# DLRM tower: how many transposed feature banks the tensor engine waits for before the pairwise dot products

A Trainium2 kernel in raw Bass, reviewed for correctness before it was run.

## The reference

~~~python
import numpy as np
import jax
import jax.numpy as jnp
def _softmax(x, axis=-1):
    return jax.nn.softmax(x, axis=axis)
def _gelu(x):
    return jax.nn.gelu(x, approximate=True)
def _silu(x):
    return jax.nn.silu(x)
def _sigmoid(x):
    return jax.nn.sigmoid(x)
def _layernorm(x, axis=-1, eps=1e-05):
    m = jnp.mean(x, axis=axis, keepdims=True)
    v = jnp.var(x, axis=axis, keepdims=True)
    return (x - m) / jnp.sqrt(v + eps)
def _scatter_add(tgt, idx, src, axis=0):
    return tgt.at[idx].add(src)
def _segment_sum(src, seg, n):
    return jax.ops.segment_sum(src, seg, n)
kernel_name = 'mk_dlrm_tower_d1_rec_r8_a28f98'
def setup_inputs(seed: int=0):
    np.random.seed(seed)
    _w = jnp.asarray
    def _rec_inputs():
        import jax
        import jax.numpy as jnp
        _tk = jax.random.key(seed)
        ids = jnp.stack([jax.random.randint(jax.random.fold_in(_tk, 200 + f), (512,), 0, v, jnp.int32) for f, v in enumerate([125000, 1000, 1250, 1250, 1250, 1250, 12500, 1000, 12500, 12500, 12500, 12500, 1000, 1250, 1250, 12500, 12500, 1000, 1000, 12500, 1250, 1250, 1000, 1000, 1250, 1250])], axis=1)
        tbl_0 = 0.05 * jax.random.normal(jax.random.fold_in(_tk, 500 + 0), (125000, 128), jnp.float32)
        tbl_1 = 0.05 * jax.random.normal(jax.random.fold_in(_tk, 500 + 1), (1000, 128), jnp.float32)
        tbl_2 = 0.05 * jax.random.normal(jax.random.fold_in(_tk, 500 + 2), (1250, 128), jnp.float32)
        tbl_3 = 0.05 * jax.random.normal(jax.random.fold_in(_tk, 500 + 3), (1250, 128), jnp.float32)
        tbl_4 = 0.05 * jax.random.normal(jax.random.fold_in(_tk, 500 + 4), (1250, 128), jnp.float32)
        tbl_5 = 0.05 * jax.random.normal(jax.random.fold_in(_tk, 500 + 5), (1250, 128), jnp.float32)
        tbl_6 = 0.05 * jax.random.normal(jax.random.fold_in(_tk, 500 + 6), (12500, 128), jnp.float32)
        tbl_7 = 0.05 * jax.random.normal(jax.random.fold_in(_tk, 500 + 7), (1000, 128), jnp.float32)
        tbl_8 = 0.05 * jax.random.normal(jax.random.fold_in(_tk, 500 + 8), (12500, 128), jnp.float32)
        tbl_9 = 0.05 * jax.random.normal(jax.random.fold_in(_tk, 500 + 9), (12500, 128), jnp.float32)
        tbl_10 = 0.05 * jax.random.normal(jax.random.fold_in(_tk, 500 + 10), (12500, 128), jnp.float32)
        tbl_11 = 0.05 * jax.random.normal(jax.random.fold_in(_tk, 500 + 11), (12500, 128), jnp.float32)
        tbl_12 = 0.05 * jax.random.normal(jax.random.fold_in(_tk, 500 + 12), (1000, 128), jnp.float32)
        tbl_13 = 0.05 * jax.random.normal(jax.random.fold_in(_tk, 500 + 13), (1250, 128), jnp.float32)
        tbl_14 = 0.05 * jax.random.normal(jax.random.fold_in(_tk, 500 + 14), (1250, 128), jnp.float32)
        tbl_15 = 0.05 * jax.random.normal(jax.random.fold_in(_tk, 500 + 15), (12500, 128), jnp.float32)
        tbl_16 = 0.05 * jax.random.normal(jax.random.fold_in(_tk, 500 + 16), (12500, 128), jnp.float32)
        tbl_17 = 0.05 * jax.random.normal(jax.random.fold_in(_tk, 500 + 17), (1000, 128), jnp.float32)
        tbl_18 = 0.05 * jax.random.normal(jax.random.fold_in(_tk, 500 + 18), (1000, 128), jnp.float32)
        tbl_19 = 0.05 * jax.random.normal(jax.random.fold_in(_tk, 500 + 19), (12500, 128), jnp.float32)
        tbl_20 = 0.05 * jax.random.normal(jax.random.fold_in(_tk, 500 + 20), (1250, 128), jnp.float32)
        tbl_21 = 0.05 * jax.random.normal(jax.random.fold_in(_tk, 500 + 21), (1250, 128), jnp.float32)
        tbl_22 = 0.05 * jax.random.normal(jax.random.fold_in(_tk, 500 + 22), (1000, 128), jnp.float32)
        tbl_23 = 0.05 * jax.random.normal(jax.random.fold_in(_tk, 500 + 23), (1000, 128), jnp.float32)
        tbl_24 = 0.05 * jax.random.normal(jax.random.fold_in(_tk, 500 + 24), (1250, 128), jnp.float32)
        tbl_25 = 0.05 * jax.random.normal(jax.random.fold_in(_tk, 500 + 25), (1250, 128), jnp.float32)
        _rk = jax.random.fold_in(_tk, 7)
        r_dense_x = -0.000514642 + 1.00011 * jax.random.normal(jax.random.fold_in(_rk, 101), (512, 128), jnp.float32)
        W_top1 = 0.0456912 * jax.random.normal(jax.random.fold_in(_tk, 801), (479, 512), jnp.float32)
        W_top2 = 0.0441942 * jax.random.normal(jax.random.fold_in(_tk, 802), (512, 256), jnp.float32)
        W_top3 = 0.0625 * jax.random.normal(jax.random.fold_in(_tk, 803), (256, 1), jnp.float32)
        b_top1 = jnp.zeros((512,), jnp.float32)
        b_top2 = jnp.zeros((256,), jnp.float32)
        return (r_dense_x, ids, tbl_0, tbl_1, tbl_2, tbl_3, tbl_4, tbl_5, tbl_6, tbl_7, tbl_8, tbl_9, tbl_10, tbl_11, tbl_12, tbl_13, tbl_14, tbl_15, tbl_16, tbl_17, tbl_18, tbl_19, tbl_20, tbl_21, tbl_22, tbl_23, tbl_24, tbl_25, W_top1, b_top1, W_top2, b_top2, W_top3)
    r_dense_x, ids, tbl_0, tbl_1, tbl_2, tbl_3, tbl_4, tbl_5, tbl_6, tbl_7, tbl_8, tbl_9, tbl_10, tbl_11, tbl_12, tbl_13, tbl_14, tbl_15, tbl_16, tbl_17, tbl_18, tbl_19, tbl_20, tbl_21, tbl_22, tbl_23, tbl_24, tbl_25, W_top1, b_top1, W_top2, b_top2, W_top3 = _rec_inputs()
    def _L0_rec_setup():
        import jax, jax.numpy as jnp
        import numpy as np
        F = 26
        D = 128
        B = 2048
        _TRIU_I, _TRIU_J = np.triu_indices(F + 1, k=1)
        _TRIU_I = jnp.asarray(_TRIU_I)
        _TRIU_J = jnp.asarray(_TRIU_J)
        key = jax.random.key(seed)
        k1, k2 = jax.random.split(key)
        sparse_x = jax.random.normal(k1, (B, F, D), dtype=jnp.float32)
        dense_x = jax.random.normal(k2, (B, D), dtype=jnp.float32)
        return {'sparse_x': sparse_x, 'dense_x': dense_x}
    _L0_rec_all = _L0_rec_setup()
    _L0_rec_in = {k: v for k, v in _L0_rec_all.items() if k in ()}
    del _L0_rec_all
    return {'r_dense_x': r_dense_x, 'ids': ids, 'tbl_0': tbl_0, 'tbl_1': tbl_1, 'tbl_2': tbl_2, 'tbl_3': tbl_3, 'tbl_4': tbl_4, 'tbl_5': tbl_5, 'tbl_6': tbl_6, 'tbl_7': tbl_7, 'tbl_8': tbl_8, 'tbl_9': tbl_9, 'tbl_10': tbl_10, 'tbl_11': tbl_11, 'tbl_12': tbl_12, 'tbl_13': tbl_13, 'tbl_14': tbl_14, 'tbl_15': tbl_15, 'tbl_16': tbl_16, 'tbl_17': tbl_17, 'tbl_18': tbl_18, 'tbl_19': tbl_19, 'tbl_20': tbl_20, 'tbl_21': tbl_21, 'tbl_22': tbl_22, 'tbl_23': tbl_23, 'tbl_24': tbl_24, 'tbl_25': tbl_25, 'W_top1': W_top1, 'b_top1': b_top1, 'W_top2': W_top2, 'b_top2': b_top2, 'W_top3': W_top3}
def reference(r_dense_x, ids, tbl_0, tbl_1, tbl_2, tbl_3, tbl_4, tbl_5, tbl_6, tbl_7, tbl_8, tbl_9, tbl_10, tbl_11, tbl_12, tbl_13, tbl_14, tbl_15, tbl_16, tbl_17, tbl_18, tbl_19, tbl_20, tbl_21, tbl_22, tbl_23, tbl_24, tbl_25, W_top1, b_top1, W_top2, b_top2, W_top3):
    import jax
    import jax.numpy as jnp
    def _L0_rec_ref(sparse_x, dense_x):
        import jax, jax.numpy as jnp
        import numpy as np
        F = 26
        D = 128
        B = 2048
        _TRIU_I, _TRIU_J = np.triu_indices(F + 1, k=1)
        _TRIU_I = jnp.asarray(_TRIU_I)
        _TRIU_J = jnp.asarray(_TRIU_J)
        combined = jnp.concatenate([sparse_x, dense_x[:, None, :]], axis=1)
        interact = jnp.einsum('bfd,bgd->bfg', combined, combined)
        return interact[:, _TRIU_I, _TRIU_J]
    e = jnp.stack([tbl_0[ids[:, 0]], tbl_1[ids[:, 1]], tbl_2[ids[:, 2]], tbl_3[ids[:, 3]], tbl_4[ids[:, 4]], tbl_5[ids[:, 5]], tbl_6[ids[:, 6]], tbl_7[ids[:, 7]], tbl_8[ids[:, 8]], tbl_9[ids[:, 9]], tbl_10[ids[:, 10]], tbl_11[ids[:, 11]], tbl_12[ids[:, 12]], tbl_13[ids[:, 13]], tbl_14[ids[:, 14]], tbl_15[ids[:, 15]], tbl_16[ids[:, 16]], tbl_17[ids[:, 17]], tbl_18[ids[:, 18]], tbl_19[ids[:, 19]], tbl_20[ids[:, 20]], tbl_21[ids[:, 21]], tbl_22[ids[:, 22]], tbl_23[ids[:, 23]], tbl_24[ids[:, 24]], tbl_25[ids[:, 25]]], axis=1)
    z = _L0_rec_ref(e, r_dense_x)
    z = z.reshape(z.shape[0], -1)
    h = jnp.concatenate([z, r_dense_x], axis=1)
    h = jnp.maximum(h @ W_top1 + b_top1, 0.0)
    h = jnp.maximum(h @ W_top2 + b_top2, 0.0)
    y = h @ W_top3
    return y
_drawn_inputs = setup_inputs
def setup_inputs(seed=0):
    import zlib
    import numpy as np
    out = dict(_drawn_inputs(seed))
    spreads = {'b_top1': (0.0, 0.1), 'b_top2': (0.0, 0.1)}
    factors = {}
    for name, (base, spread) in spreads.items():
        noise = np.random.default_rng([zlib.crc32(name.encode()), seed]).standard_normal(out[name].shape)
        drawn = base * np.exp(spread * noise) if base else spread * noise
        out[name] = jnp.asarray(drawn.astype(out[name].dtype))
    for name, factor in factors.items():
        out[name] = (out[name] * factor).astype(out[name].dtype)
    return out
~~~

## The kernel before

This version read memory that it had not written, or went out of bounds:

~~~text
RuntimeError: Attempt to read data for sbuf tensor combined_t (id: 14) accessed memory that's partially uninitialized
~~~

~~~python
import concourse.bass as bass
from concourse import mybir
from contextlib import ExitStack
B, D, P = 512, 128, 128
TILES = B // P
FEATURES = 26
DENSE = FEATURES
SLOTS = FEATURES + 1
PAIRS = SLOTS * (SLOTS - 1) // 2
H1, H2 = 512, 256
ROWS = [125000, 1000, 1250, 1250, 1250, 1250, 12500, 1000, 12500, 12500, 12500, 12500, 1000,
        1250, 1250, 12500, 12500, 1000, 1000, 12500, 1250, 1250, 1000, 1000, 1250, 1250]
ONE_HOT = [1, 7, 12, 17, 18, 22, 23, 2]
GATHERED = [f for f in range(FEATURES) if f not in ONE_HOT]
ORDER = GATHERED + ONE_HOT + [DENSE]
N_HOT, N_GATHERED = len(ONE_HOT), len(GATHERED)
ROW_PARTS = 125
CHUNKS = [ROWS[f] // ROW_PARTS for f in ONE_HOT]
MAX_CHUNKS = max(CHUNKS)
QUAD = 32
QUADS = P // QUAD
COLS = SLOTS - 1
QCOLS = -(-COLS // QUADS)
BANK = 512
GROUP = 4
BANK_GROUPS = 4
DOT_BANKS = QUAD // BANK_GROUPS
HOT_RING, TABLE_RING, IDB_RING, W_RING, GATHER_RING = 8, 2, 3, 2, 2
W_CHUNKS = QCOLS + 1
def quad_cols(q):
    return min(QCOLS, COLS - q * QCOLS)
def plan():
    banks = [(t, s) for t in range(TILES) for s in range(0, N_GATHERED, GROUP)]
    steps = []
    for i in range(N_HOT):
        steps += [("hot", i), ("weights", i)]
        if i >= 1:
            steps.append(("transpose", *banks.pop(0)))
    for c in range(N_HOT, W_CHUNKS):
        steps.append(("weights", c))
    for t in range(TILES):
        while banks and banks[0][0] == t:
            steps.append(("transpose", *banks.pop(0)))
        steps.append(("dots", t))
        if banks:
            steps.append(("transpose", *banks.pop(0)))
        steps += [("layer1", t), ("layer2", t)]
    return steps
def dlrm_kernel(nc, ids, hot_ids, dense_t, tables, w_pairs, w_dense, w2, b2, w3, out):
    f32, f32r, i32 = mybir.dt.float32, mybir.dt.float32r, mybir.dt.int32
    ALU, ACT = mybir.AluOpType, mybir.ActivationFunctionType
    STEPS = plan()
    with ExitStack() as ctx:
        def sb(name, shape, dt=f32):
            return ctx.enter_context(nc.sbuf_tensor(name, shape, dt))
        def pb(name):
            return ctx.enter_context(nc.psum_tensor(name, [P, BANK], f32))
        def sem(name):
            return ctx.enter_context(nc.semaphore(name))
        idx = sb("idx", [P, TILES * FEATURES], i32)
        n_raw, n_dots = TABLE_RING * MAX_CHUNKS * D, QUADS * COLS * QUAD
        shared = sb("shared", [P, max(n_raw + IDB_RING * B, n_dots)])
        table_raw = shared[0:ROW_PARTS, 0:n_raw].rearrange("p (r n) -> p r n", r=TABLE_RING)
        hot_ids_b = shared[0:ROW_PARTS, n_raw:n_raw + IDB_RING * B].bitcast(i32).rearrange(
            "p (r b) -> p r b", r=IDB_RING)
        dots = shared[:, 0:n_dots].rearrange("p (j g k) -> p j g k", j=QUADS, g=COLS)
        row_numbers = {c: sb(f"row_numbers{c}", [ROW_PARTS, c]) for c in sorted(set(CHUNKS))}
        table_hi = sb("table_hi", [ROW_PARTS, TABLE_RING, MAX_CHUNKS * D], f32r)
        table_lo = sb("table_lo", [ROW_PARTS, TABLE_RING, MAX_CHUNKS * D], f32r)
        one_hot = sb("one_hot", [ROW_PARTS, HOT_RING, B], f32r)
        gathered = sb("gathered", [P, GATHER_RING, N_GATHERED, D])
        combined_t = sb("combined_t", [P, TILES, QUAD, QUADS, QUAD])
        x_t = sb("x_t", [P, B])
        x_hi = sb("x_hi", [P, B], f32r)
        x_lo = sb("x_lo", [P, B], f32r)
        pairs = sb("pairs", [P, 2, QUADS, QCOLS, QUAD])
        pairs_hi = sb("pairs_hi", [P, QCOLS, P], f32r)
        pairs_lo = sb("pairs_lo", [P, QCOLS, P], f32r)
        w1_raw = sb("w1_raw", [P, W_RING, H1])
        w1_hi = sb("w1_hi", [P, W_CHUNKS, H1], f32r)
        w1_lo = sb("w1_lo", [P, W_CHUNKS, H1], f32r)
        w2_sb = sb("w2_sb", [P, H1 // P, H2])
        b2_b = sb("b2_b", [P, H2])
        w3_b = sb("w3_b", [P, H2])
        h1 = sb("h1", [P, H1])
        h1_t = sb("h1_t", [P, H1])
        h2 = sb("h2", [P, H2])
        h2_w3 = sb("h2_w3", [P, H2])
        y = sb("y", [P, TILES])
        ident = sb("ident", [P, P])
        slot_banks = [pb(f"slot_bank{i}") for i in range(2)]
        dot_banks = [pb(f"dot_bank{i}") for i in range(3)]
        h_bank = pb("h_bank")
        ht_bank = pb("ht_bank")
        ids_in, x_in, w2_in, b2_in, w3_in = (sem(n) for n in ("ids_in", "x_in", "w2_in", "b2_in", "w3_in"))
        hot_ids_in = [sem(f"hot_ids_in{i}") for i in range(IDB_RING)]
        table_in = [sem(f"table_in{i}") for i in range(TABLE_RING)]
        w1_in = [sem(f"w1_in{i}") for i in range(W_RING)]
        n_banks = -(-N_GATHERED // GROUP)
        rows_in = [[sem(f"rows_in{r}_{g}") for g in range(n_banks)] for r in range(GATHER_RING)]
        shuffled = [sem(f"shuffled{i}") for i in range(2)]
        y_out = sem("y_out")
        ident_zero, ident_done, rows_numbered = sem("ident_zero"), sem("ident_done"), sem("rows_numbered")
        pads_done = sem("pads_done")
        table_hi_done, table_lo_done = sem("table_hi_done"), sem("table_lo_done")
        hot_built, hot_used = sem("hot_built"), sem("hot_used")
        transposed, slot_bank_free = sem("transposed"), sem("slot_bank_free")
        x_hi_done, x_lo_done, x_slot_done = sem("x_hi_done"), sem("x_lo_done"), sem("x_slot_done")
        w1_hi_done, w1_lo_done = sem("w1_hi_done"), sem("w1_lo_done")
        dot_bank_full = sem("dot_bank_full")
        dots_even, dots_odd = sem("dots_even"), sem("dots_odd")
        pairs_hi_done, pairs_lo_done = sem("pairs_hi_done"), sem("pairs_lo_done")
        h1_full, h1_done, h1t_full, h1t_done = sem("h1_full"), sem("h1_done"), sem("h1t_full"), sem("h1t_done")
        h2_full, h2_done, h2_relu, y_done = sem("h2_full"), sem("h2_done"), sem("h2_relu"), sem("y_done")
        block = ctx.enter_context(nc.Block())
        def hot_slot(i):
            return combined_t[:, :, :, :, i].rearrange("p t k j -> p t j k")
        def by_batch(ap):
            return ap.rearrange("p (t j k) -> p t j k", t=TILES, j=QUADS)
        bank_no, banks_by_tile, k = {}, {}, 0
        for step in STEPS:
            if step[0] in ("hot", "transpose"):
                bank_no[step] = k
                k += 1
                if step[0] == "transpose":
                    banks_by_tile[step[1]] = k
        hot_before = [sum(CHUNKS[:i]) for i in range(N_HOT + 1)]
        DOT_RING = len(dot_banks)
        def dots_emptied(eng, n):
            eng.wait_ge(dots_even, (n + 1) // 2)
            if n >= 2:
                eng.wait_ge(dots_odd, n // 2)
        @block.sync
        def _(sp):
            sp.dma_start(idx[:], ids).then_inc(ids_in, 16)
            def load_hot(i):
                if i >= IDB_RING:
                    sp.wait_ge(hot_built, hot_before[i - IDB_RING + 1])
                sp.dma_start(hot_ids_b[:, i % IDB_RING, :],
                             hot_ids[i:i + 1, :].partition_broadcast(ROW_PARTS).rearrange("p o b -> p (o b)")
                             ).then_inc(hot_ids_in[i % IDB_RING], 16)
                if i >= TABLE_RING:
                    sp.wait_ge(table_lo_done, i - TABLE_RING + 1)
                n = CHUNKS[i] * D
                src = tables[ONE_HOT[i]].rearrange("(p c) d -> p (c d)", p=ROW_PARTS)
                for lo, hi in ((0, 112), (112, ROW_PARTS)):
                    sp.dma_start(table_raw[lo:hi, i % TABLE_RING, 0:n], src[lo:hi, :]
                                 ).then_inc(table_in[i % TABLE_RING], 16)
            def load_w1(c):
                if c >= W_RING:
                    sp.wait_ge(w1_lo_done, c - W_RING + 1)
                src = w_pairs[:, c * H1:(c + 1) * H1] if c < QCOLS else w_dense
                sp.dma_start(w1_raw[:, c % W_RING, :], src).then_inc(w1_in[c % W_RING], 16)
            for i in range(TABLE_RING):
                load_hot(i)
            sp.dma_start(x_t[:], dense_t).then_inc(x_in, 16)
            load_w1(0)
            load_w1(1)
            for i in range(TABLE_RING, N_HOT):
                load_hot(i)
                if i < W_CHUNKS:
                    load_w1(i)
            for c in range(N_HOT, W_CHUNKS):
                load_w1(c)
            sp.dma_start(w2_sb[:], w2.rearrange("(c p) n -> p c n", p=P)).then_inc(w2_in, 16)
            sp.dma_start(b2_b[:], b2.partition_broadcast(P).rearrange("p o n -> p (o n)")).then_inc(b2_in, 16)
            sp.dma_start(w3_b[:], w3.partition_broadcast(P).rearrange("p o n -> p (o n)")).then_inc(w3_in, 16)
            for t in range(TILES):
                dots_emptied(sp, DOT_BANKS * (t + 1))
                if t == 0:
                    sp.wait_ge(pads_done, 3)
                if t >= 2:
                    sp.wait_ge(pairs_hi_done, t - 1)
                    sp.wait_ge(pairs_lo_done, t - 1)
                for j in range(QUADS):
                    for q in range(QUADS):
                        n = quad_cols(q)
                        sp.dma_start(pairs[q * QUAD:q * QUAD + SLOTS, t % 2, j, 0:n, :],
                                     dots[j * QUAD:j * QUAD + SLOTS, j, q * QCOLS:q * QCOLS + n, :]
                                     ).then_inc(shuffled[t % 2], 16)
                if t >= 1:
                    sp.wait_ge(y_done, t)
                    sp.dma_start(out[(t - 1) * P:t * P, :], y[:, t - 1:t]).then_inc(y_out, 16)
            sp.wait_ge(y_done, TILES)
            sp.dma_start(out[(TILES - 1) * P:B, :], y[:, TILES - 1:TILES]).then_inc(y_out, 16)
            sp.wait_ge(y_out, 16 * TILES)
        @block.gpsimd
        def _(pool):
            for c in row_numbers:
                pool.iota(row_numbers[c][:], pattern=[[1, c]], base=0, channel_multiplier=c,
                          allow_small_or_imprecise_dtypes=True).then_inc(rows_numbered, 1)
            pool.memset(ident[:], 0.0).then_inc(ident_zero, 1)
            pool.wait_ge(ident_zero, 1)
            pool.affine_select(out=ident[:], in_=ident[:], compare_op=ALU.not_equal, fill=1.0,
                               base=0, pattern=[[-1, P]], channel_multiplier=1).then_inc(ident_done, 1)
            pool.wait_ge(ids_in, 16)
            for t in range(TILES):
                for n, f in enumerate(GATHERED):
                    if t >= GATHER_RING and n % GROUP == 0:
                        pool.wait_ge(transposed, (t - GATHER_RING) * n_banks + n // GROUP + 1)
                    pool.indirect_dma_start(
                        gathered[:, t % GATHER_RING, n, :], None, tables[f],
                        bass.IndirectOffsetOnAxis(ap=idx[:, t * FEATURES + f:t * FEATURES + f + 1], axis=0)
                    ).then_inc(rows_in[t % GATHER_RING][n // GROUP], 16)
        @block.scalar
        def _(act):
            def split_table(i):
                act.wait_ge(table_in[i % TABLE_RING], 32 * (i // TABLE_RING + 1))
                if i >= TABLE_RING:
                    act.wait_ge(hot_used, hot_before[i - TABLE_RING + 1])
                n = CHUNKS[i] * D
                act.activation(table_hi[:, i % TABLE_RING, 0:n], table_raw[:, i % TABLE_RING, 0:n],
                               ACT.Copy).then_inc(table_hi_done, 1)
            for i in range(TABLE_RING):
                split_table(i)
            act.wait_ge(x_in, 16)
            act.activation(x_hi[:], x_t[:], ACT.Copy).then_inc(x_hi_done, 1)
            act.activation(hot_slot(SLOTS - 1), by_batch(x_t[:]),
                           ACT.Copy).then_inc(x_slot_done, 1)
            for step in STEPS:
                kind, i = step[0], step[1]
                if kind == "hot":
                    n = bank_no[step]
                    act.wait_ge(hot_used, hot_before[i + 1])
                    act.activation(hot_slot(N_GATHERED + i),
                                   by_batch(slot_banks[n % 2][:]),
                                   ACT.Copy).then_inc(slot_bank_free, 1)
                    if i + TABLE_RING < N_HOT:
                        split_table(i + TABLE_RING)
                elif kind == "weights":
                    if i < W_CHUNKS:
                        act.wait_ge(w1_in[i % W_RING], 16 * (i // W_RING + 1))
                        act.activation(w1_hi[:, i, :], w1_raw[:, i % W_RING, :], ACT.Copy).then_inc(w1_hi_done, 1)
                elif kind == "transpose":
                    n, s = bank_no[step], step[2]
                    g = min(GROUP, N_GATHERED - s)
                    act.wait_ge(transposed, i * n_banks + s // GROUP + 1)
                    act.activation(combined_t[:, i, :, :, s:s + g].rearrange("p k j g -> p g j k"),
                                   slot_banks[n % 2][:, 0:g * P].rearrange("p (g j k) -> p g j k", g=g, j=QUADS),
                                   ACT.Copy).then_inc(slot_bank_free, 1)
                elif kind == "dots":
                    for m in range(1, DOT_BANKS, 2):
                        n = i * DOT_BANKS + m
                        act.wait_ge(dot_bank_full, n + 1)
                        if i >= 1 and m == 1:
                            act.wait_ge(shuffled[(i - 1) % 2], 16 * QUADS * QUADS * ((i - 1) // 2 + 1))
                        act.activation(
                            dots[:, :, :, m * BANK_GROUPS:(m + 1) * BANK_GROUPS].rearrange("p j g k -> p k j g"),
                            dot_banks[n % DOT_RING][:, 0:BANK_GROUPS * QUADS * COLS].rearrange(
                                "p (k j g) -> p k j g", k=BANK_GROUPS, j=QUADS), ACT.Copy).then_inc(dots_odd, 1)
                elif kind == "layer1":
                    act.wait_ge(shuffled[i % 2], 16 * QUADS * QUADS * (i // 2 + 1))
                    if i >= 1:
                        act.wait_ge(h1_full, i)
                    act.activation(pairs_hi[:].rearrange("p g (j k) -> p j g k", j=QUADS), pairs[:, i % 2],
                                   ACT.Copy).then_inc(pairs_hi_done, 1)
                    act.wait_ge(h1_full, i + 1)
                    if i >= 1:
                        act.wait_ge(h1t_full, i)
                    act.activation(h1[:], h_bank[:], ACT.Relu).then_inc(h1_done, 1)
        @block.vector
        def _(dve):
            dve.memset(combined_t[:, :, :, :, SLOTS:QUAD], 0.0).then_inc(pads_done, 1)
            dve.memset(pairs[:, :, :, 0, :], 1.0).then_inc(pads_done, 1)
            dve.memset(pairs[:, :, :, 1:QCOLS, :], 0.0).then_inc(pads_done, 1)
            def split_table(i):
                dve.wait_ge(table_hi_done, i + 1)
                if i >= TABLE_RING:
                    dve.wait_ge(hot_used, hot_before[i - TABLE_RING + 1])
                n = CHUNKS[i] * D
                dve.tensor_tensor(table_lo[:, i % TABLE_RING, 0:n], table_raw[:, i % TABLE_RING, 0:n],
                                  table_hi[:, i % TABLE_RING, 0:n].bitcast(f32),
                                  ALU.subtract).then_inc(table_lo_done, 1)
            split_table(0)
            dve.wait_ge(rows_numbered, len(row_numbers))
            for step in STEPS:
                kind, i = step[0], step[1]
                if kind == "hot":
                    if i + 1 < N_HOT:
                        split_table(i + 1)
                    dve.wait_ge(hot_ids_in[i % IDB_RING], 16 * (i // IDB_RING + 1))
                    for c in range(CHUNKS[i]):
                        n = hot_before[i] + c
                        if n >= HOT_RING:
                            dve.wait_ge(hot_used, n - HOT_RING + 1)
                        dve.tensor_scalar(one_hot[:, n % HOT_RING, :], hot_ids_b[:, i % IDB_RING, :],
                                          row_numbers[CHUNKS[i]][:, c:c + 1], None,
                                          ALU.is_equal).then_inc(hot_built, 1)
                    if i == 0:
                        dve.wait_ge(x_hi_done, 1)
                        dve.tensor_tensor(x_lo[:], x_t[:], x_hi[:].bitcast(f32), ALU.subtract).then_inc(x_lo_done, 1)
                elif kind == "weights":
                    if i < W_CHUNKS:
                        dve.wait_ge(w1_hi_done, i + 1)
                        dve.tensor_tensor(w1_lo[:, i, :], w1_raw[:, i % W_RING, :], w1_hi[:, i, :].bitcast(f32),
                                          ALU.subtract).then_inc(w1_lo_done, 1)
                elif kind == "dots":
                    for m in range(0, DOT_BANKS, 2):
                        n = i * DOT_BANKS + m
                        dve.wait_ge(dot_bank_full, n + 1)
                        if i >= 1 and m == 0:
                            dve.wait_ge(shuffled[(i - 1) % 2], 16 * QUADS * QUADS * ((i - 1) // 2 + 1))
                        dve.tensor_copy(
                            dots[:, :, :, m * BANK_GROUPS:(m + 1) * BANK_GROUPS].rearrange("p j g k -> p k j g"),
                            dot_banks[n % DOT_RING][:, 0:BANK_GROUPS * QUADS * COLS].rearrange(
                                "p (k j g) -> p k j g", k=BANK_GROUPS, j=QUADS)).then_inc(dots_even, 1)
                elif kind == "layer1":
                    dve.wait_ge(pairs_hi_done, i + 1)
                    dve.tensor_tensor(pairs_lo[:].rearrange("p g (j k) -> p j g k", j=QUADS), pairs[:, i % 2],
                                      pairs_hi[:].bitcast(f32).rearrange("p g (j k) -> p j g k", j=QUADS),
                                      ALU.subtract).then_inc(pairs_lo_done, 1)
                elif kind == "layer2":
                    dve.wait_ge(h1t_full, i + 1)
                    dve.tensor_copy(h1_t[:], ht_bank[:]).then_inc(h1t_done, 1)
                    if i == 0:
                        dve.wait_ge(b2_in, 16)
                        dve.wait_ge(w3_in, 16)
                    dve.wait_ge(h2_full, i + 1)
                    dve.tensor_tensor(h2[:], h_bank[:, 0:H2], b2_b[:], ALU.add).then_inc(h2_done, 1)
                    dve.wait_ge(h2_done, i + 1)
                    dve.scalar_tensor_tensor(out=h2_w3[:], in0=h2[:], scalar=0.0, in1=w3_b[:], op0=ALU.max,
                                             op1=ALU.mult, accum_out=y[:, i:i + 1]).then_inc(y_done, 1)
        @block.tensor
        def _(pe):
            pe.wait_ge(ident_done, 1)
            for step in STEPS:
                kind, i = step[0], step[1]
                if kind in ("hot", "transpose"):
                    n = bank_no[step]
                    bank = slot_banks[n % 2]
                    if n >= 2:
                        pe.wait_ge(slot_bank_free, n - 1)
                if kind == "hot":
                    pe.wait_ge(table_lo_done, i + 1)
                    r = i % TABLE_RING
                    for c in range(CHUNKS[i]):
                        m = hot_before[i] + c
                        pe.wait_ge(hot_built, m + 1)
                        pe.matmul(bank[:], table_hi[:, r, c * D:(c + 1) * D], one_hot[:, m % HOT_RING, :],
                                  start=(c == 0), stop=False)
                        last = pe.matmul(bank[:], table_lo[:, r, c * D:(c + 1) * D], one_hot[:, m % HOT_RING, :],
                                         start=False, stop=(c == CHUNKS[i] - 1))
                        last.then_inc(hot_used, 1)
                elif kind == "transpose":
                    s = step[2]
                    g = min(GROUP, N_GATHERED - s)
                    pe.wait_ge(rows_in[i % GATHER_RING][s // GROUP], 16 * g * (i // GATHER_RING + 1))
                    for m in range(g):
                        last = pe.transpose(bank[:, m * P:(m + 1) * P], gathered[:, i % GATHER_RING, s + m, :], ident[:])
                    last.then_inc(transposed, 1)
                elif kind == "dots":
                    if i == 0:
                        pe.wait_ge(x_slot_done, 1)
                        pe.wait_ge(pads_done, 1)
                    pe.wait_ge(slot_bank_free, banks_by_tile[i])
                    for m in range(DOT_BANKS):
                        n = i * DOT_BANKS + m
                        bank = dot_banks[n % DOT_RING]
                        if n >= DOT_RING:
                            dots_emptied(pe, n - DOT_RING + 1)
                        for g in range(BANK_GROUPS):
                            k = m * BANK_GROUPS + g
                            last = pe.matmul(bank[:, g * QUADS * COLS:(g + 1) * QUADS * COLS],
                                             combined_t[:, i, k].rearrange("p j s -> p (j s)"),
                                             combined_t[:, i, k, :, 1:SLOTS],
                                             start=True, stop=True)
                        last.then_inc(dot_bank_full, 1)
                elif kind == "layer1":
                    if i == 0:
                        pe.wait_ge(x_lo_done, 1)
                        pe.wait_ge(w1_lo_done, W_CHUNKS)
                    else:
                        pe.wait_ge(h2_done, i)
                    parts = [(x_hi[:, i * P:(i + 1) * P], x_lo[:, i * P:(i + 1) * P], QCOLS)]
                    parts += [(pairs_hi[:, c, :], pairs_lo[:, c, :], c) for c in range(QCOLS)]
                    for n, (hi, lo, c) in enumerate(parts):
                        if n == 1:
                            pe.wait_ge(pairs_lo_done, i + 1)
                        pe.matmul(h_bank[:], hi, w1_hi[:, c, :], start=(n == 0), stop=False)
                        pe.matmul(h_bank[:], hi, w1_lo[:, c, :], start=False, stop=False)
                        last = pe.matmul(h_bank[:], lo, w1_hi[:, c, :], start=False, stop=(n == len(parts) - 1))
                    last.then_inc(h1_full, 1)
                elif kind == "layer2":
                    pe.wait_ge(h1_done, i + 1)
                    if i >= 1:
                        pe.wait_ge(h1t_done, i)
                    for c in range(H1 // P):
                        last = pe.transpose(ht_bank[:, c * P:(c + 1) * P], h1[:, c * P:(c + 1) * P], ident[:])
                    last.then_inc(h1t_full, 1)
                    if i == 0:
                        pe.wait_ge(w2_in, 16)
                    pe.wait_ge(h1t_done, i + 1)
                    for c in range(H1 // P):
                        last = pe.matmul(h_bank[:, 0:H2], h1_t[:, c * P:(c + 1) * P], w2_sb[:, c, :],
                                         start=(c == 0), stop=(c == H1 // P - 1))
                    last.then_inc(h2_full, 1)
def pair_row(f, g):
    f, g = min(f, g), max(f, g)
    return f * SLOTS - f * (f + 1) // 2 + g - f - 1
def kernel(**inputs):
    import numpy as np
    import concourse.bacc as bacc
    from concourse.bass_utils import run_bass_kernel_spmd
    a = {name: np.ascontiguousarray(x) for name, x in inputs.items()}
    w_pairs = np.zeros((P, QCOLS, H1), a["W_top1"].dtype)
    for g in range(1, SLOTS):
        q, c = divmod(g - 1, QCOLS)
        for f in range(g):
            w_pairs[q * QUAD + f, c] = a["W_top1"][pair_row(ORDER[f], ORDER[g])]
    w_pairs[SLOTS, 0] = a["b_top1"]
    arrays = {
        "ids": np.ascontiguousarray(a["ids"].reshape(TILES, P, FEATURES).transpose(1, 0, 2).reshape(P, -1)),
        "hot_ids": np.ascontiguousarray(a["ids"].T[ONE_HOT]),
        "dense_t": np.ascontiguousarray(a["r_dense_x"].T),
        "w_pairs": w_pairs.reshape(P, -1),
        "w_dense": np.ascontiguousarray(a["W_top1"][PAIRS:]),
        "w2": a["W_top2"],
        "b2": a["b_top2"].reshape(1, H2),
        "w3": a["W_top3"].reshape(1, H2),
    }
    for f in range(FEATURES):
        arrays[f"tbl_{f}"] = a[f"tbl_{f}"]
    nc = bacc.Bacc("TRN2", target_bir_lowering=False, num_devices=1)
    aps = {name: nc.dram_tensor(name, x.shape, mybir.dt.from_np(x.dtype), kind="ExternalInput").ap()
           for name, x in arrays.items()}
    out = nc.dram_tensor("out", (B, 1), mybir.dt.float32, kind="ExternalOutput").ap()
    dlrm_kernel(nc, aps["ids"], aps["hot_ids"], aps["dense_t"], [aps[f"tbl_{f}"] for f in range(FEATURES)],
                aps["w_pairs"], aps["w_dense"], aps["w2"], aps["b2"], aps["w3"], out)
    r = run_bass_kernel_spmd(nc, [arrays], core_ids=[0])
    return r.results[0]["out"]
~~~

## The change

The kernel gathers 18 embedding features by indirect DMA and selects 8 small-table features by one-hot matmuls. It evacuates both kinds through two alternating PSUM banks into `combined_t`, forms per-sample pair dots, and runs a three-layer MLP. The change recomputes the threshold that the tensor engine waits for on `slot_bank_free` before each tile's dots. `banks_before[t]` now counts every bank, hot or transposed, that precedes `("dots", t)` in the plan, so all slots the tile reads have been evacuated.

~~~diff
--- before.py
+++ after.py
@@ -116,15 +116,15 @@
         def hot_slot(i):
             return combined_t[:, :, :, :, i].rearrange("p t k j -> p t j k")
         def by_batch(ap):
             return ap.rearrange("p (t j k) -> p t j k", t=TILES, j=QUADS)
-        bank_no, banks_by_tile, k = {}, {}, 0
+        bank_no, banks_before, k = {}, {}, 0
         for step in STEPS:
             if step[0] in ("hot", "transpose"):
                 bank_no[step] = k
                 k += 1
-                if step[0] == "transpose":
-                    banks_by_tile[step[1]] = k
+            elif step[0] == "dots":
+                banks_before[step[1]] = k
         hot_before = [sum(CHUNKS[:i]) for i in range(N_HOT + 1)]
         DOT_RING = len(dot_banks)
         def dots_emptied(eng, n):
             eng.wait_ge(dots_even, (n + 1) // 2)
@@ -351,9 +351,9 @@
                 elif kind == "dots":
                     if i == 0:
                         pe.wait_ge(x_slot_done, 1)
                         pe.wait_ge(pads_done, 1)
-                    pe.wait_ge(slot_bank_free, banks_by_tile[i])
+                    pe.wait_ge(slot_bank_free, banks_before[i])
                     for m in range(DOT_BANKS):
                         n = i * DOT_BANKS + m
                         bank = dot_banks[n % DOT_RING]
                         if n >= DOT_RING:
~~~

## The check

The check is the build for the chip, then a run in the instruction-level simulator with its race detector on. The run must end, and the outputs must be finite and agree with the reference within bounds. The ways it can end:

A. it passes
B. a data race: two accesses to the same memory (SBUF, PSUM or DRAM) that nothing orders, a PSUM bank conflict among them
C. a semaphore race: a wait that different increments can meet, or an increment or clear that is not ordered with a wait and can change what the wait sees
D. deadlock or hang: instructions wait on each other for ever, whether the build finds the cycle, the simulator stops, or the run times out
E. NaN or inf turns up in an output or on the way
F. wrong values: finite, but they differ from the reference by more than the check allows
G. a read of memory that was never written or still holds another tile's data, or an access out of bounds
H. the build refuses the kernel: no space, an operand or instruction that the hardware rules do not allow, or a check of the builder such as low-precision accumulation
I. the chip stops the program with an error

## The review, before the run

**Threshold in the changed code.** The bank numbers follow from `plan()`.
- hot0=0, hot1=1, T(0,0)=2, hot2=3, T(0,4)=4, hot3=5, T(0,8)=6, hot4=7.
- T(0,12)=8, hot5=9, T(0,16)=10, hot6=11, T(1,0)=12, hot7=13, T(1,4)=14.

The old value for tile 0 was 11, which left out hot6 and hot7. The slot ring, which waits for `n - 1`, forced hot6 but not hot7. Slot 25 could therefore be unwritten, which matches the reported error.

The new values are 15, 18, 23 and 28. All four keys exist before `banks_before[i]` is used.

**Coverage of `combined_t` at dots 0.**
- Slots 0–17 come from T(0,*) and slots 18–25 from the hot steps. Both are covered by `slot_bank_free >= 15`.
- Slot 26 is covered by `x_slot_done`, and slots 27–31 by `pads_done >= 1`, the first memset. No byte is left over.

**Deadlock from the higher wait.** ACT alone increments `slot_bank_free`, in step order. Its 15th increment is T(1,4), before its own dots 0. Nothing up to there needs a dot bank. Weights 7 needs `load_w1(7)`, which needs `w1_lo_done >= 6`, and DVE supplies that after hot 5. There is no cycle. Dots 1 to 3 have the same shape.

**`shared` reused as `dots`.** This place deserves the least trust. `dots` takes 3328 of 4096 words, so it covers `table_raw` (2560) and part of `hot_ids_b`.
- Before dots 0 the PE has waited for `table_lo_done >= 8` and `hot_built >= 66`.
- Those waits cover DVE's reads, and through `table_hi_done` and the load semaphores they cover ACT's reads and the DMA writes.
- Both writers wait for `dot_bank_full`, so the reuse is ordered.
- ACT and DVE write interleaved but disjoint `k` ranges.

**Dot banks.** There are three. `dots_emptied(pe, n - DOT_RING + 1)` splits into ceil and floor counts. Eight banks per tile keep the parity of `m` equal to that of `n`. Four outputs of 104 columns use 416 of 512. Each is a single start/stop matmul, so clearing the written bits loses no data.

**Shuffle.** Sixteen DMAs of 16 give 256 per tile, and the waits ask for 256 or 512. Tile t+2 on the same semaphore waits for `pairs_hi_done >= t + 1`, which follows ACT's own wait. `dots` is rewritten only after `shuffled[(i - 1) % 2]`. The `pairs` pads are ordered by `pads_done >= 3` on the issuing queue.

**Rings.**
- `gathered` waits for `transposed`, which is ordered by tile.
- `table_raw`, `w1_raw`, `hot_ids_b` and `one_hot` each wait for their last reader.
- No semaphore mixes increments of two ring turns.

**MLP.**
- `h_bank` alternates under `h1_done`, `h2_full` and `h2_done`.
- `pairs_hi` waits for `h1_full >= i`. `pairs_lo` inherits that through `pairs_hi_done`.
- `h1`, `h1_t` and `ht_bank` are each guarded.
- DVE waits for `h2_done` before reading `h2`.
- `h2_w3` is rewritten on DVE with no direct wait, and nothing else reads it. DVE's own wait for `h2_done` just before each write orders these writes.
- SP waits for `y_done >= t` after shuffle t. DVE finishes layer2 of t-1 before dots t, so this cannot block.

**Layout and values.** Batch is `j * 32 + k` throughout. `pairs[q*32+s, j, c, k]` pairs slot s with slot q*7+c+1, which matches `w_pairs`. Rows with f >= g have zero weight. `b_top1` rides on row 27, column 0, where the memset holds 1.0. `pair_row` agrees with `triu_indices(27, 1)`, and swapped order is harmless because dots are symmetric. The hi/lo split keeps three products in fp32 accumulation.

**Space and build.** SBUF comes to about 203 KiB of roughly 208 usable (the Trainium skill, "SBUF — State Buffer"). PSUM uses 7 of 8 banks. The change adds no operand or instruction, and the earlier version was built and ran.

Everything after dots 0 was not shown to run before. That is the remaining risk, mostly an ordering or numeric surprise.

A 86%, B 4%, C 2%, D 2%, E 1%, F 3%, G 1%, H 0.5%, I 0.5%

Forecast: A.

## The result

The version passed the check.

## Why

**What the earlier run decides.** The version before stopped with a read of `combined_t` that was "partially uninitialized". Only the dot matmuls read `combined_t`, so the fault lay in what the tensor engine waits for before dots. The change touches only that threshold, and the version after passed.

**The count.** In `plan()` order the banks before `("dots", 0)` are:
- hot0=0, hot1=1, T(0,0)=2, hot2=3, T(0,4)=4
- hot3=5, T(0,8)=6, hot4=7, T(0,12)=8, hot5=9
- T(0,16)=10, hot6=11, T(1,0)=12, hot7=13, T(1,4)=14

`banks_by_tile[0]` was 11, one past the last transposed bank of tile 0. The slot ring already made the tensor engine wait for more: at bank 14, `pe.wait_ge(slot_bank_free, n - 1)` asks for 13. Thirteen frees cover banks 0 to 12. They do not cover bank 13, hot7, which fills slot 25. The dots of tile 0 could therefore read slot 25 before it was written.

**Why 15 is enough.** `banks_before[0]` is 15. Only ACT increments `slot_bank_free`, in the same step order in which `bank_no` is numbered, so a value of n proves that banks 0 to n-1 were evacuated. Slot 26 is held by `pe.wait_ge(x_slot_done, 1)`, and slots 27 to 31 by `pe.wait_ge(pads_done, 1)`, since the first memset is the one over `combined_t`. A value of 14 would also cover everything tile 0 reads; the fifteenth free belongs to tile 1.

For tiles 1 to 3 the old and new numbers are the same: 18, 23 and 28. Each hot evacuation writes its slot for all four tiles, so the single missing wait sat at tile 0.

**Why it does not block.** All 15 frees come from steps that precede `("dots", 0)` on both engines. A slip to 16, for example by recording `k` at `layer1`, would hang. `("dots", 0)` stands before T(1,8), bank 15, in the plan. The tensor engine would wait at dots 0 for ACT's free of bank 15, while ACT waited in its own dots 0 for `dot_bank_full`, which the tensor engine posts only once it is past that wait. Not run.

**The reuse of `shared`.** `dots` lies over `table_raw` and part of `hot_ids_b`. Both writers first wait for `dot_bank_full`. The tensor engine posts that only after it has waited for `table_lo_done` up to 8 and `hot_built` up to 66, so the old readers have finished. Later tiles wait for `shuffled[(i - 1) % 2]` at 256 or 512. In this plan `("layer1", i - 1)` stands before `("dots", i)`, so ACT has already met the same wait there and DVE follows it through `pairs_hi_done`. The wait at dots repeats that guard and would matter if the plan moved dots ahead of the previous layer1. Not run.

**Dot banks.** Eight banks per tile keep the parity of `n` equal to that of `m`. The ceil and floor in `dots_emptied` therefore count exactly the even and odd evacuations.

**What is not settled.** The old message names no slot and no tile. Slot 25 at tile 0 comes from the count, and the pass agrees with it. No run isolates the other waits, and the pass does not show that each of them is needed.

## On a chip

The pass leaves open whether the `float32r` hi/lo split is as accurate on the chip as in the simulator; nothing shown settles that. The same-engine reuse of `h2` and `h2_w3` on VectorE does not rest on in-order execution alone: in the code the waits for `h2_full` and `h2_done` order it.

## The review in hindsight

The review was right. The step that decided it was numbering all 15 banks before dots 0. It then saw that the ring wait "forced hot6 but not hot7", and checked that slots 0 to 31 are each covered by one of three waits. It closed the opposite risk too, by placing the 15th free, T(1,4), before ACT's own dots 0.

It listed the new values 15, 18, 23 and 28 but gave the old value, 11, for tile 0 alone. Written out, the old map gives 11, 18, 23 and 28, so the change alters one number only. That would have narrowed the risk of the edit itself to tile 0.

The reuse of `shared`, which it trusted least, was rightly closed by `table_lo_done >= 8` and `hot_built >= 66` reaching both writers through `dot_bank_full`.

## What to carry to other kernels

When a wait threshold is computed from a plan, number every producer and check that the count covers all kinds that fill the buffer the consumer reads, not only the kind named after the consumer's tile. A ring wait can hide most of such a gap, as here, where it reached 13 and one more was needed. Then check the other side: the threshold must not count a producer that comes after the waiter in its own program order. Before reading a counting semaphore's value as a prefix, check that its increments must land in the numbered order; here one engine makes them all in that order.
